# A change to a kernel

A Trainium2 kernel in raw Bass. Each change is traced through the code before it is run; then its result is given, and at the end why.

## The inputs

From the reference program:

~~~python
kernel_name = 'mk_gnn_preln_d2_gnn_r8_4a36c8'
~~~

The reference program's inputs, by name, type and shape:

~~~text
x: float32 [6250, 128]
src: int32 [100000]
dst: int32 [100000]
edge_type_16: int32 [100000]
L0_gnn_basis1: float32 [8, 128, 128]
L0_gnn_w_comp1: float32 [16, 8]
L0_gnn_loop_w1: float32 [128, 128]
L0_gnn_bias1: float32 [128]
L0_gnn_basis2: float32 [8, 128, 128]
L0_gnn_w_comp2: float32 [16, 8]
L0_gnn_loop_w2: float32 [128, 128]
L0_gnn_bias2: float32 [128]
L1_gnn_W1: float32 [128, 128]
L1_gnn_a1_src: float32 [4, 32]
L1_gnn_a1_dst: float32 [4, 32]
L1_gnn_b1: float32 [128]
L1_gnn_g1: float32 [128]
L1_gnn_beta1: float32 [128]
L1_gnn_W2: float32 [128, 128]
L1_gnn_a2_src: float32 [4, 32]
L1_gnn_a2_dst: float32 [4, 32]
L1_gnn_b2: float32 [128]
L1_gnn_g2: float32 [128]
L1_gnn_beta2: float32 [128]
~~~

## The kernel

This version passes the check below. Parts that the changes do not touch are left out, as marked.

~~~python
import concourse.bass as bass
from concourse import mybir
from contextlib import ExitStack
N = 6250
E = 100000
D = 128
NR = 16
NBAS = 8
P = 128
NW = 49
NPAD = NW * P
LASTROWS = N - (NW - 1) * P
RF = 112
TPR = 7
RL = TPR * P
NT = RF * TPR
NS = 832
NG = -(-E // P)
NGS = NG + NW - 1
# ... lines 20 to 28 stand in the diff
EVERY = 9
NK = (NS - 1 - FIRST) // EVERY + 1
# ... lines 31 to 33 left out
NSG = 16
BIG = 1.0e30
# ... lines 36 to 38 left out
HW = NW // 2
SLOW_STORES = (24, 30)
# ... lines 41 to 46 stand in the diff
NB = len(CLOSE) + 1
LASTK = CLOSE[-1][2]
WEIGHTS = {b + 1 + i: (j, i) for j, (b, _, _) in enumerate(CLOSE) for i in range(14)}
# ... lines 50 to 57 left out
NPAIR = (NW + 1) // 2
# ... lines 59 to 62 left out
def counted(text, first=1):
    return {name: first + i for i, name in enumerate(text.split())}
CONST = counted("ones zero ident iota identb hm0 hm1 hm2 hm3 hm negs ios tri sli")
# ... lines 66 to 76 stand in the diff
               " dcs pf pb als dx ff ll cl fe ep ee sc")
PREP = counted("tran0 tran1 tran2 ald0 tran3 ald1 tran4 ald2 tran5 ald3 tran6 ald4 tran7 ald5 ald6 ald7 dcr ft cc mt far")
A3V = counted("a0 r0 a1 r1 a2 LL AC0 AC1 AC2 AC3 AC4 AC5 AC6 AC7")
ACP = 52 * CW // 8
# ... lines 81 to 83 left out
    def __init__(self, sem, names, base=0):
        self.sem, self.names, self.base, self.n = sem, names, base, base
    def at(self, name, turn=0):
        return self.base + turn * len(self.names) + self.names[name]
# ... lines 88 to 91 left out
def build(nc, I, out, dbg=None):
    f32 = mybir.dt.float32
    i32 = mybir.dt.int32
# ... lines 95 to 99 left out
    with ctx:
        def sb(name, shape, dt=f32):
            return ctx.enter_context(nc.sbuf_tensor(name, shape, dt))
        def sem(name):
            return ctx.enter_context(nc.semaphore(name))
        Tt = [nc.dram_tensor(f"Ttab{l}", [NR * NROW, D], f32).ap() for l in range(2)]
        T2 = [nc.dram_tensor(f"Gtab{l}", [NROW, 132], f32).ap() for l in range(2)]
        X1D = nc.dram_tensor("X1D", [NROW, D], f32).ap()
# ... lines 108 to 116 stand in the diff
        IL = sb("IL", [P, NS])
        OFF = sb("OFF", [1, NS], i32)
# ... lines 119 to 133 stand in the diff
        ab = sb("ab", [P, 2, 8])
        gcol = sb("gcol", [P, 2, 3])
# ... lines 136 to 142 stand in the diff
        rstd = sb("rstd", [P, NW])
# ... lines 144 to 151 stand in the diff
        FF = sb("FF", [1, 132])
        PF = sb("PF", [1, 132])
        PB = sb("PB", [1, 132])
        ST = sb("ST", [1, 132])
        SB = sb("SB", [1, 132])
        left = sb("left", [1, 1], i32)
        CC = sb("CC", [1, 2, P])
# ... lines 159 to 165 stand in the diff
        mix_par = [sem(f"mix_params{l}") for l in range(2)]
        first_params, params = sem("first_params"), sem("params")
# ... lines 168 to 172 left out
        stats, scaled, stat_root = sem("layer_stats"), sem("layer_scale"), sem("layer_root")
        flagv, flagp = Steps(sem("flag_vector"), FLAGV), sem("flag_sum")
        ranked, sorted_ = sem("ranked"), sem("sorted")
        s_const, s_ready, s_row, s_rank, s_sc, s_back = (sem(f"sort_{n}") for n in ("const", "ready", "row", "rank", "scatter", "back"))
        tv, ta = Steps(sem("tables_vector"), TABV), Steps(sem("tables_scalar"), TABA)
        tp, tg = Steps(sem("tables_tensor"), TABP), Steps(sem("tables_gpsimd"), TABG)
        hn_made, hn_turned, hT_made = sem("hn_made"), sem("hn_turned"), sem("hT_made")
        row_mm, row_a, row_v, row_self = sem("row_products"), sem("row_evicted_scalar"), sem("row_evicted_vector"), sem("row_self")
# ... lines 181 to 187 stand in the diff
        out_norm = sem("out_norm")
        px, xw_made = sem("out_products"), sem("out_evicted")
# ... lines 190 to 192 left out
        rest_done = sem("rest_done")
        late = sem("late_cleared")
# ... lines 195 to 197 left out
        gat_mm, gat_add, gat_scale = sem("gat_products"), sem("gat_added"), sem("gat_scaled")
        endv, end_exp = Steps(sem("end_vector"), ENDV), sem("end_exp")
        o_sum, tail_clear = sem("end_weighed"), sem("tail_cleared")
        o_turned, ot_made, bst_made = sem("end_turned"), sem("end_transposed"), sem("bn_stats")
        bnv, bn_root = Steps(sem("bn_vector"), BNV), sem("bn_root")
        elu_parts, elu_made = sem("elu_parts"), sem("elu_made")
        pr_mm, pr_a, pr_v, t2_sem = sem("project_products"), sem("project_scalar"), sem("project_vector"), sem("t2")
        x3_sem = [sem(f"x3_{g}") for g in range(4)]
        y_turned, y_made, out_sem = sem("out_turned"), sem("out_summed"), sem("out")
        OFT, TIX = TIL[0:1, :], TIL[64:65, :].bitcast(mybir.dt.uint16)[:, 0:NS]
        XW, AC = XA[:, 0:52 * CW], XA[:, 52 * CW:2 * 52 * CW]
        xa2 = XA[:, :].rearrange("p (x c) -> p x c", x=2)
        hn, hT = H[:, 0:2, :], H[:, 2:4, :]
        acw = AC[:, :].rearrange("p (w c) -> p w c", c=CW)
        xww = XW[:, :].rearrange("p (w c) -> p w c", c=CW)
# ... lines 213 to 220 stand in the diff
        share = st6[:, :, :].rearrange("p w k -> p (w k)")[:, 0:NW * 4].rearrange("p (w h) -> p w h", h=4)
        wgt = GID[:, 0:2 * 52 * 4].bitcast(f32).rearrange("p (a e) -> p a e", a=2)
        part = H[:, :, :].rearrange("p (x k) f -> p x k f", x=2)
        wci = wc[:, :, :].rearrange("p a b -> p (a b)").bitcast(i32)
        WIN, RSTW = wci[0:1, 0:NKP], wci[0:1, NKP:NKP + NW]
        flat = [Gr[0:RF, k * RL:(k + 1) * RL] for k in range(9)]
        fsi, fdi, fri, fni = [x.bitcast(i32) for x in flat[0:4]]
        dF, sF, gF, lF, tF = flat[4:9]
        small = Gr[0:RF, 9 * RL:9 * RL + 64]
        iosS = Gr[:, 9 * RL + 64:9 * RL + 64 + NS]
# ... lines 231 to 248 stand in the diff
        RSTA, RSTD = (CC[0:1, k, 0:NW].bitcast(i32) for k in range(2))
        ODX, RSTX = SB[0:1, 0:NKP].bitcast(i32), CC[0:1, 0, NW:2 * NW].bitcast(i32)
# ... lines 251 to 264 left out
        TB = [Sr[:, (j + 1) * 2048:(j + 2) * 2048] for j in range(3)]
        X0 = Sr[:, SRR * P:SRR * P + NW * P]
        x3 = X0.rearrange("p (w f) -> p w f", f=P)
# ... lines 268 to 274 stand in the diff
        REST = E - (RF - 1) * RL
        MIX_BANK = (0, 2, 3, 4)
# ... lines 277 to 282 left out
        def v3(t):
            return t.rearrange("p (h s) -> p h s", h=4)
# ... lines 285 to 297 left out
        def registers(e, name, n):
            return [e.alloc_register(f"{name}_{j}") for j in range(n)]
        def off(e, reg, top):
            return e.snap(reg, min_val=0, max_val=top)
        TBV = []
        for u in range(NW + NTURN):
            TBV.append((TBV[u - 3] if u >= 3 else 0) + (32 if u in SLOW_STORES else 16))
        def wait_store(e, u):
# ... lines 306 to 311 stand in the diff
            return [make(k) for k in range(k0, k0 + TAIL)]
        def finish(x):
            for _ in x:
                pass
        def rank(e):
            flagged = e.alloc_register("unsorted")
            e.reg_load(flagged, flag[0:1, 0:1])
            with e.If_ne(flagged, 0):
# ... lines 320 to 324 left out
                def one_row(r):
                    e.sem_inc(s_ready, 1)
# ... lines 327 to 350 left out
                e.sem_inc(s_rank, 1)
            e.nop().then_inc(ranked, 1)
        def rows(e):
            flagged = e.alloc_register("unsorted")
            e.reg_load(flagged, flag[0:1, 0:1])
            with e.If_ne(flagged, 0):
                with e.Fori(0, RF - 1) as r:
                    e.wait_ge(s_ready, 1)
                    e.sem_clear(s_ready)
                    e.dma_start(f_db.bitcast(i32), i_dst[bass.ds(r * RL, RL)].partition_broadcast(RF)).then_inc(s_row, 16)
                e.wait_ge(s_ready, 1)
                e.sem_clear(s_ready)
                e.dma_start(f_db[:, 0:REST].bitcast(i32), i_dst[(RF - 1) * RL:E].partition_broadcast(RF)).then_inc(s_row, 16)
        def reorder(e):
            flagged = e.alloc_register("unsorted")
            e.reg_load(flagged, flag[0:1, 0:1])
            with e.If_ne(flagged, 0):
# ... lines 368 to 374 left out
                e.sem_inc(s_const, 1)
                e.wait_ge(s_rank, 1)
                with e.Fori(0, RL) as j:
# ... lines 378 to 380 left out
                    for k in range(3):
                        e.indirect_dma_start(out=SRT[k][0:RF * RL, :], out_offset=bass.IndirectOffsetOnAxis(ap=f_one[:, 0:1], axis=0),
                                             in_=f_one[:, 1 + k:2 + k], in_offset=None).then_inc(s_sc, 16)
                    e.drain()
                e.dma_start(SRT[1][RF * RL:RF * RL + 1, :], fdi[RF - 1:RF, RL - 1:RL]).then_inc(s_sc, 16)
# ... lines 386 to 516 left out
        def turn_parts(e, k, to):
            rows, sums = (parts_of(k)[:, x, :] for x in range(2))
# ... lines 519 to 532 left out
        def tables_vector(e):
            def then(ins, name):
                tv.done(ins, name)
            def after(name):
                e.wait_ge(tv.sem, tv.at(name))
            e.wait_ge(sorted_, 1)
            then(e.tensor_copy(dF, fdi), "dF")
            then(e.tensor_copy(sF, fsi), "sF")
# ... lines 541 to 556 left out
            e.wait_ge(tp.sem, tp.at("rp"))
# ... lines 558 to 570 left out
            for b in range(TPR):
                if b:
                    after(f"pm{b - 1}")
                then(e.tensor_scalar(out=selt, in0=iosS[0:RF, :], scalar1=cs[:, b:b + 1], scalar2=None, op0=ALU.is_ge), f"sel{b}")
                after(f"sel{b}")
# ... lines 576 to 591 stand in the diff
            yield
            e.wait_ge(const, CONST["sli"])
            then(e.tensor_scalar(out=slh, in0=sli, scalar1=6, scalar2=6, op0=ALU.arith_shift_right, op1=ALU.arith_shift_left), "slh")
            after("slh")
            then(e.tensor_copy(slk[:, 0:TPR], slh), "slk")
            then(e.tensor_scalar(out=sli, in0=sli, scalar1=TG - 1, scalar2=None, op0=ALU.bitwise_and), "sli")
            after("sli")
            then(e.tensor_copy(slb[:, 0:TPR], sli), "slb")
            then(e.tensor_scalar(out=wbi, in0=wb, scalar1=1024.0, scalar2=None, op0=ALU.add), "wbi")
            after("wbi")
            then(e.tensor_scalar(out=wbi, in0=wbi, scalar1=7, scalar2=7, op0=ALU.arith_shift_right, op1=ALU.arith_shift_left), "wbs")
            after("wbs")
            then(e.tensor_copy(wb2[:, 0:7], wbi), "wb2")
            then(e.tensor_scalar(out=wbf, in0=wb, scalar1=1024.0, scalar2=None, op0=ALU.add), "wbf")
            after("wbf")
            then(e.tensor_tensor(wb2[:, 7:14], wbf, wb2[:, 0:7], ALU.subtract), "wb2l")
# ... lines 608 to 610 left out
            for h in range(2):
# ... lines 612 to 615 left out
                e.wait_ge(ta.sem, ta.at(f"dst{h}"))
# ... lines 617 to 619 left out
            for h in range(2):
                e.wait_ge(ta.sem, ta.at(f"oft{h}"))
# ... lines 622 to 657 left out
            then(e.tensor_copy(RSTW, PWK[:, 0:NW]), "rstw")
            then(e.tensor_scalar(out=RSTA, in0=PWK[:, 0:NW], scalar1=float(CW), scalar2=None, op0=ALU.mult), "rsta")
# ... lines 660 to 665 stand in the diff
            then(e.memset(CONT[:, :], -BIG), "cont0")
            e.wait_ge(ta.sem, ta.at("kl1"))
            then(e.tensor_tensor(PFR[:, :], PBR[:, :], DST[0:1, :], ALU.not_equal), "pfr")
            after("cont0")
            then(e.tensor_tensor(CONT[:, 1:NS], PBR[:, 0:NS - 1], DST[0:1, 1:NS], ALU.not_equal), "cont1")
# ... lines 671 to 679 stand in the diff
                    then(e.tensor_scalar(out=ab[:, l, 4 * k:4 * k + 4], in0=hm[:, :], scalar1=acol[:, l, k:k + 1], scalar2=None, op0=ALU.mult), f"{n}{l}")
                yield
        def onward_vector(e, k, wregs):
            u = NW + k
            if k % 8 == 0:
                e.wait_ge(tv.sem, tv.at("rstd"))
# ... lines 686 to 699 left out
        def outward_vector(e, k, wregs, xregs):
# ... lines 701 to 710 left out
            e.scalar_tensor_tensor(
                out=XT[k % 3], in0=AC[:, bass.ds(off(e, wregs[k % 8], 50 * CW), P)], scalar=0.0,
                in1=X0[:, bass.ds(off(e, xregs[k % 8], (NW - 1) * P), P)], op0=ALU.max, op1=ALU.add).then_inc(x1_made, 1)
            yield
            e.wait_ge(x1_made, k + 1)
            e.bn_stats(st6[:, j, :], XT[k % 3]).then_inc(out_norm, 1)
            e.wait_ge(out_norm, 2 * k + 1)
            e.bn_aggr(mv[:, j, :], st6[:, j, :]).then_inc(out_norm, 1)
            e.wait_ge(out_norm, 2 * k + 2)
            e.tensor_scalar(out=rstd[:, j:j + 1], in0=mv[:, j, 1:2], scalar1=EPS, scalar2=None, op0=ALU.add).then_inc(out_var, 1)
# ... lines 721 to 733 left out
        def vector(e):
# ... lines 735 to 738 left out
            e.memset(acw[:, NW - 1, 0:D], 0.0).then_inc(ready, 1)
            for t, v in ((fsi, 0), (fri, 0)):
                e.memset(t, v).then_inc(ready, 1)
            e.wait_ge(const, CONST["ident"])
            mixv.done(e.tensor_reduce(out=mkb, in_=ident[:, :].rearrange("p (b h) -> p b h", b=NBAS), axis=AX, op=ALU.add), "mkb")
# ... lines 744 to 750 stand in the diff
                e.wait_ge(mixv.sem, mixv.at(f"w{l}"))
                mixv.done(e.tensor_reduce(out=wcb[l], in_=w3, axis=AX, op=ALU.add), f"c{l}")
                e.wait_ge(mixv.sem, mixv.at(f"c{l}"))
                mixv.done(e.tensor_tensor(wdg[l].rearrange("p (r h) -> p r h", h=16), wcb[l].unsqueeze(2).to_broadcast([P, NR, 16]),
                                          mkh.unsqueeze(1).to_broadcast([P, NR, 16]), ALU.mult), f"wdg{l}")
# ... lines 756 to 764 stand in the diff
                e.tensor_scalar(out=rstd[:, sl], in0=mv[:, sl, 1], scalar1=EPS, scalar2=None, op0=ALU.add).then_inc(scaled, 1)
            def scale(g):
# ... lines 767 to 770 left out
                e.scalar_tensor_tensor(out=nb[:, sl], in0=mv[:, sl, 0], scalar=-1.0, in1=rstd[:, sl], op0=ALU.mult, op1=ALU.mult).then_inc(scaled, 1)
# ... lines 772 to 776 left out
            flagv.done(e.tensor_copy(dF, fdi), "dF")
# ... lines 778 to 788 left out
            for w in range(-1, NW):
# ... lines 790 to 793 left out
                for k in (1, 3):
# ... lines 795 to 797 left out
                    e.tensor_copy(TB[w % 3][:, k * 512:(k + 1) * 512], B[k][:, :]).then_inc(row_v, 1)
# ... lines 799 to 801 left out
                e.tensor_tensor(acw[:, w, 0:D], B[4][:, 0:P], rb[0][:, :], ALU.add).then_inc(row_v, 1)
# ... lines 803 to 810 left out
            for L in range(2):
                if L == 0:
                    e.wait_ge(params, PARAMS)
                    e.wait_ge(tv.sem, tv.at("rstd"))
                    e.wait_ge(row_v, 3 * NW)
                    e.wait_ge(tg.sem, tg.at("of31"))
                    e.wait_ge(ta.sem, ta.at("oft1"))
# ... lines 818 to 878 left out
                e.nop().then_inc(rest_done, 1)
            e.memset(pen[:, :], -BIG).then_inc(late, 1)
            e.memset(FF[:, :], -BIG).then_inc(late, 1)
# ... lines 882 to 887 stand in the diff
            T = L * NC
            adv = xww[:, 0:NW, 132:136]
# ... lines 890 to 896 stand in the diff
            av(e.tensor_copy(a3w[:, 0:NW, 0, :], adv), "a0")
            e.wait_ge(a3v.sem, a3v.at("a0", L))
            av(e.tensor_tensor(art[0], adv, a3w[:, 0:NW, 0, :], ALU.subtract), "r0")
# ... lines 900 to 906 left out
            e.wait_ge(tv.sem, tv.at("rows"))
            e.wait_ge(ta.sem, ta.at("wx1"))
            def prep(c):
                t = T + c
                c0 = c * CH
                def then(ins, name):
                    pv.done(ins, name, t)
                def after(name, back=0):
# ... lines 915 to 921 stand in the diff
                    if k < 8:
                        for s in range(c0 + 4 * k, c0 + 4 * k + 4):
                            e.tensor_scalar(out=sel(s), in0=iota[:, :], scalar1=DL[:, s:s + 1], scalar2=None,
# ... lines 925 to 933 left out
                e.wait_ge(pa.sem, pa.at("dx", t))
# ... lines 935 to 991 left out
                then(e.tensor_tensor(zz[:, 0, :], zz[:, 0, :], zz[:, 1, :], ALU.subtract), "sb")
# ... lines 993 to 1138 left out
            e.bn_stats(acw[:, NW - 1, P:P + 6], acw[:, NW - 1, 0:LASTROWS]).then_inc(bst_made, 1)
# ... lines 1140 to 1154 left out
            for k in range(1, len(CK) + 2):
# ... lines 1156 to 1164 left out
                if L == 0:
                    for q in range(a // 2, (b + 1) // 2):
                        if q not in PAIRS_A:
                            w0, w1 = 2 * q, min(2 * q + 2, NW)
                            e.wait_ge(pr_mm, q + 1)
                            e.tensor_copy(XW[:, w0 * CW:w1 * CW], B[q % 8][:, 0:(w1 - w0) * CW]).then_inc(pr_v, 1)
# ... lines 1171 to 1175 left out
        def tables_scalar(e):
            def then(ins, name):
                ta.done(ins, name)
            def half(name, dst, h, width=P):
                e.wait_ge(tp.sem, tp.at(f"{name}{h}"))
                then(e.copy(dst[:, hsl[h]], B[7][0:width, 0:HS]), f"{name}{h}")
            for _ in range(17):
                yield
            for k, (b0, b1) in enumerate(((0, 4), (4, TPR))):
                e.wait_ge(tp.sem, tp.at(f"gid{k}"))
# ... lines 1186 to 1194 left out
            for h in range(2):
                e.wait_ge(tp.sem, tp.at(f"oft{h}"))
                then(e.copy(TIL[0:64, hsl[h]], B[7][0:64, 0:HS]), f"oft{h}")
# ... lines 1198 to 1207 stand in the diff
            yield
            half("il", IL, 1)
            yield
            e.wait_ge(tv.sem, tv.at("rstd"))
# ... lines 1212 to 1220 left out
        def onward_scalar(e, k, aregs, dregs):
            u = NW + k
            if k % 8 == 0:
                e.wait_ge(tv.sem, tv.at("rstd"))
# ... lines 1225 to 1229 left out
            e.activation(hn[:, u % 2, :], AC[:, bass.ds(off(e, aregs[k % 8], 50 * CW), P)], ACT.Relu).then_inc(hn_made, 1)
            yield
            yield
            for i in range(5):
                if i < 4:
# ... lines 1235 to 1237 left out
                    e.copy(TB[u % 3][:, i * 512:(i + 1) * 512], B[3 + (5 * k + i) % 2][:, :]).then_inc(row_a, 1)
                else:
                    e.wait_ge(row_a, 2 * NW + 4 * k + 4)
                    wait_store(e, u - 1)
                    e.dma_start(rows_of(1, bass.ds(off(e, dregs[k % 8], NPAD), P)), TB[u % 3]).then_inc(tb_sem[u % 3], 16)
                yield
        def outward_scalar(e, k, aregs, dregs):
# ... lines 1245 to 1255 left out
            e.dma_start(X1D[bass.ds(rd, P), :], XT[k % 3]).then_inc(x1_sem[k % 3], 16)
# ... lines 1257 to 1261 left out
            e.activation(hn[:, j, :], XT[k % 3], ACT.Relu, bias=nb[:, j:j + 1], scale=rstd[:, j:j + 1]).then_inc(hn_made, 1)
# ... lines 1263 to 1267 left out
            e.copy(XW[:, bass.ds(off(e, aregs[k % 8], NW * CW), CW)], B[3 + k % 2][:, 0:CW]).then_inc(xw_made, 1)
            if k >= 3:
                e.wait_ge(tg_sem[k % 3], 16 * (k // 3))
            e.copy(STG[k % 3], B[3 + k % 2][:, 0:132]).then_inc(xw_made, 1)
# ... lines 1272 to 1275 left out
            e.dma_start(T2[0][bass.ds(off(e, dregs[k % 8], NPAD), P), :], STG[k % 3]).then_inc(tg_sem[k % 3], 16)
            yield
        apos = {"add": 0, "self": 0}
        def scalar(e):
# ... lines 1280 to 1298 left out
            def normed(u):
# ... lines 1300 to 1303 left out
                e.activation(hn[:, u % 2, :], acw[:, u, 0:D], ACT.Relu, bias=nb[:, u:u + 1], scale=rstd[:, u:u + 1]).then_inc(hn_made, 1)
# ... lines 1305 to 1311 left out
            e.wait_ge(mixv.sem, mixv.at("c0"))
            normed(0)
            normed(1)
            for w in range(NW):
                for k in (0, 2):
# ... lines 1317 to 1321 left out
                    e.copy(TB[w % 3][:, k * 512:(k + 1) * 512], B[k][:, :]).then_inc(row_a, 1)
# ... lines 1323 to 1362 left out
            for L in range(2):
                gat_scalar(e, L, (aregs, dregs))
# ... lines 1365 to 1375 stand in the diff
                    e.wait_ge(pp.sem, pp.at(name, t - back))
                def vector_done(name, back=0):
                    e.wait_ge(pv.sem, pv.at(name, t - back))
                for k in range(12):
                    g = k - 1
                    if 0 <= g < 8:
                        o = ((c0 + 4 * g) % SR) * P
                        e.wait_ge(sel_made, L * NS + c0 + 4 * g + 4)
# ... lines 1384 to 1389 left out
                    if 0 <= g < 8:
# ... lines 1391 to 1395 left out
                        then(e.copy(sts[:, g % 2, :], B[3 + g % 2][:, 0:256].bitcast(bf16)), f"evac{g}")
# ... lines 1397 to 1409 stand in the diff
                    vector_done("s1", 1)
                then(e.copy(dx[:, :], B[6][:, 0:2 * P]), "dx")
# ... lines 1412 to 1445 left out
            def turned_rows(k):
                n = L * NTURN + k
                if n == 0:
                    e.wait_ge(tv.sem, tv.at("rstd"))
# ... lines 1450 to 1479 left out
            for k in range(len(CK) + 2):
# ... lines 1481 to 1491 left out
                if k >= 2 and L == 0:
                    for q in PAIRS_A:
                        if q // 2 == k - 2:
                            e.wait_ge(pr_mm, q + 1)
                            e.copy(XW[:, 2 * q * CW:(2 * q + 2) * CW], B[q % 8][:, 0:2 * CW]).then_inc(pr_a, 1)
        def tables_tensor(e):
            def then(ins, name):
                tp.done(ins, name)
            def select(name, parts, free, *made):
                for h in range(2):
                    for s_, event in (*made, free):
                        e.wait_ge(s_.sem, s_.at(event))
                    n = 0
                    for lhs in parts:
                        for b in range(TPR):
                            n += 1
                            mm = e.matmul(B[7][:, 0:HS], lhs(b), Pm[:, b, h * HS:(h + 1) * HS], start=n == 1, stop=n == TPR * len(parts))
                    then(mm, f"{name}{h}")
                    free = (ta, f"{name}0")
                    yield
            def f3(x):
                return lambda b: flat3(x)[:, b, :]
# ... lines 1514 to 1518 left out
            e.wait_ge(tv.sem, tv.at("cin"))
# ... lines 1520 to 1522 left out
            e.wait_ge(tv.sem, tv.at("gid"))
            e.wait_ge(mixa, 8)
            for k, (b0, b1) in enumerate(((0, 4), (4, TPR))):
                if k:
                    e.wait_ge(ta.sem, ta.at("gid0"))
# ... lines 1528 to 1533 left out
            for h in range(2):
                if h:
                    e.wait_ge(tv.sem, tv.at("il0"))
                else:
                    e.wait_ge(ta.sem, ta.at("dst1"))
                    e.wait_ge(tv.sem, tv.at("wb2l"))
# ... lines 1540 to 1543 left out
                yield
            yield from select("oft", [lambda b: slk[:, b:b + 1].to_broadcast([RF, P]), lambda b: slb[:, b:b + 1].to_broadcast([RF, P])],
# ... lines 1546 to 1553 stand in the diff
            yield
            for l in range(2):
                e.wait_ge(ta.sem, ta.at("wx0" if l else "kl1"))
                then(e.transpose(B[7][:, 0:P], wx[l][:, 0:P], ident[:, :]), f"wt{l}")
                e.wait_ge(ta.sem, ta.at(f"wt{l}"))
                e.wait_ge(tv.sem, tv.at(f"ad{l}"))
                then(e.matmul(B[7][:, 0:8], wt[:, l, :], ab[:, l, :], start=True, stop=True), f"wx{l}")
                yield
        def turned(e, u):
# ... lines 1563 to 1565 left out
            e.transpose(B[5 + u % 2][:, 0:P], hn[:, u % 2, :], ident[:, :]).then_inc(hn_turned, 1)
        def onward_tensor(e, k):
# ... lines 1568 to 1571 left out
            for i in range(5):
# ... lines 1573 to 1587 left out
                else:
                    e.matmul(B[bk][:, 0:P], hT[:, u % 2, :], lw[1][:, :], start=True, stop=True).then_inc(row_mm, 1)
                yield
        def outward_tensor(e, k):
# ... lines 1592 to 1602 left out
            if k == 0:
                e.wait_ge(ta.sem, ta.at("wx0"))
            e.matmul(B[3 + k % 2][:, 0:CW], hT[:, u % 2, :], wx[0][:, :], start=True, stop=True).then_inc(px, 1)
            yield
            yield
        def tensor(e):
            pregs = [registers(e, f"t{k}", 16) for k in range(2)]
            kregs = [registers(e, f"tile{k}", 16) for k in range(2)]
            def mix(l, k):
                half, c = k // 2, k % 2
# ... lines 1613 to 1665 left out
                    e.wait_ge(ta.sem, ta.at("oft1"))
# ... lines 1667 to 1706 left out
        def gat_tensor(e, L, pregs):
# ... lines 1708 to 1711 left out
            def prep(c):
                t = T + c
                c0 = c * CH
                def then(ins, name):
                    pp.done(ins, name, t)
# ... lines 1717 to 1840 left out
        def gpsimd(e):
# ... lines 1842 to 1868 left out
            for l in range(2):
                n = str(l + 1)
                for dst, src in ((lw[l][:, :], I["L0_gnn_loop_w" + n]), (rb[l][:, :], row(I["L0_gnn_bias" + n])),
# ... lines 1872 to 1876 left out
                    e.dma_start(dst, src).then_inc(params, 16)
# ... lines 1878 to 1880 left out
            e.memset(XW[:, 50 * CW:52 * CW], 0.0).then_inc(tail_clear, 1)
            tg.done(e.memset(AC[:, NW * CW:52 * CW], 0.0), "ac")
            e.wait_ge(tv.sem, tv.at("cs"))
            tg.done(e.affine_select(out=small[:, 62:63], in_=ones[0:RF, 0:1], compare_op=ALU.not_equal, fill=BIG, base=-(RF - 1),
                                    pattern=[[0, 1]], channel_multiplier=1), "lastsel")
            for h in range(2):
                e.wait_ge(tv.sem, tv.at(f"il{h}"))
                tg.done(e.tensor_scalar(out=PBR[0:1, hsl[h]], in0=IL[0:1, hsl[h]], scalar1=float(NW), scalar2=None, op0=ALU.min), f"pb{h}")
                e.wait_ge(tg.sem, tg.at(f"pb{h}"))
                tg.done(e.tensor_scalar(out=OFF[0:1, hsl[h]], in0=PBR[0:1, hsl[h]], scalar1=float(CW), scalar2=None, op0=ALU.mult), f"off{h}")
                tg.done(e.tensor_scalar(out=OF3[0:1, hsl[h]], in0=PBR[0:1, hsl[h]], scalar1=12.0, scalar2=None, op0=ALU.mult), f"of3{h}")
            for L in range(2):
                if L == 0:
                    for u in range(NW - 3, NW):
                        wait_store(e, u)
                    e.wait_ge(ta.sem, ta.at("oft1"))
                    e.wait_ge(tv.sem, tv.at("dl1"))
                else:
                    e.wait_ge(rest_done, 1)
                for sn in range(NG):
                    n = L * NG + sn
                    if n >= NSG:
                        wait_gather(e, n - NSG)
                    back = sn - TG + NS - NT
                    if back >= 0:
                        e.wait_ge(slot_mm, L * NS + back + 1)
                    e.indirect_dma_start(
                        out=Gr[:, (sn + 1) % TG * P:((sn + 1) % TG + 1) * P], out_offset=None, in_=Tt[L][:, :],
                        in_offset=bass.IndirectOffsetOnAxis(ap=GID[:, sn:sn + 1], axis=0)).then_inc(gat[n % NSG], 16)
            for L in range(2):
# ... lines 1911 to 1928 stand in the diff
                    g = G3(c, 0, 128)[:, 8 * k:8 * k + 8, :].rearrange("p s (h f) -> p s h f", h=4)
                    w = G3(c, 128, 132)[:, 8 * k:8 * k + 8, :].unsqueeze(3).to_broadcast([P, 8, 4, 32])
                    e.tensor_tensor(g, g, w, ALU.mult).then_inc(wei_g, 1)
        def relay(e, L):
            for t in range(NG):
                wait_gather(e, L * NG + t)
# ... lines 1935 to 1941 stand in the diff
                e.dma_start(t[RF - 1:RF, 0:r], src[o + (RF - 1) * RL:E].rearrange("(p j) -> p j", p=1)).then_inc(sem_, 16)
            def x_load(k):
                e.dma_start(acw[:, k * XC:(k + 1) * XC, 0:D], I["x"][k * XC * P:(k + 1) * XC * P, :].rearrange("(w p) f -> p w f", p=P)).then_inc(x_sem[k], 16)
# ... lines 1945 to 1948 left out
            e.dma_start(lw[0][:, :], I["L0_gnn_loop_w1"]).then_inc(first_params, 16)
# ... lines 1950 to 1953 left out
            e.dma_start(acw[0:LASTROWS, NW - 1, 0:D], I["x"][(NW - 1) * P:N, :]).then_inc(x_sem[3], 16)
# ... lines 1955 to 1959 left out
            for w in range(NW):
                e.wait_ge(row_a, 2 * w + 2)
                e.wait_ge(row_v, 3 * w + 2)
                e.dma_start(rows_of(0, slice(w * P, (w + 1) * P)), TB[w % 3]).then_inc(tb_sem[w % 3], 16)
# ... lines 1964 to 1966 left out
                if w in SLOW_STORES:
                    l = SLOW_STORES.index(w)
                    e.dma_start(rows_of(l, slice(NPAD, NROW)), TB[0]).then_inc(tb_sem[0], 16)
            relay(e, 0)
            e.wait_ge(tv.sem, tv.at("rstd"))
            rest(e, rest_store, "rs")
            e.wait_ge(rest_done, 1)
            e.dma_start(x3[:, 0:NW - 1, :], I["x"][0:(NW - 1) * P, :].rearrange("(w p) f -> p w f", p=P)).then_inc(x2_sem, 16)
            e.wait_ge(x0_clear, 1)
# ... lines 1976 to 1987 stand in the diff
                e.dma_start(XS[:, w0:w1, :], X1D[w0 * P:w1 * P].rearrange("(w p) f -> p w f", p=P)).then_inc(x3_sem[g], 16)
            for k, (a, b) in enumerate(CK):
# ... lines 1990 to 1998 left out
        def _(e):
            vector(e)
        @block.scalar
        def _(e):
            scalar(e)
        @block.tensor
        def _(e):
            tensor(e)
        @block.gpsimd
        def _(e):
            gpsimd(e)
        @block.sync
        def _(e):
# ... lines 2012 to 2030 left out
~~~

## The check

Each version is built for the chip and then run in the instruction-level simulator with its race detector on. The run must end, and the outputs must be finite and agree with the reference within bounds. A version can fail by a data race, a semaphore race, a deadlock, NaN or inf, wrong values, a read of memory that it has not written, or a refusal by the build. The simulator fills memory that was never written with NaN and refuses most reads of bytes that still belong to an earlier tile.

## Change 1, to the kernel above

~~~diff
--- before.py
+++ after.py
@@ -20,9 +20,12 @@
 CH = 32
 NC = NS // CH
 CW = 136
-GR = 96
+GR = 64
 SR = 64
 TG = 64
+TW = 132
+TQ = 4
+NTQ = 8
 SRR = 15
 NROW = NPAD + P
 FIRST = 96
@@ -41,6 +44,7 @@
 RGCN_BANKS = ((0, 1, 2), (0, 1, 2, 7))
 PARAMS = 224
 XC = 16
+NST = 33
 SG = 8
 CLOSE = ((239, 0, 17), (399, 17, 34), (558, 34, 52), (668, 52, 64))
 PLACES = (0, 3, 6, 9, 16, 19, 22, 25)
@@ -66,11 +70,11 @@
 FLAGV = counted("dF tF lF sum flag")
 MIXV = counted("mkb mkh w0 c0 wdg0 w1 c1 wdg1")
 TABV = counted("dF sF gF tF lF wf0 wf1 wff nwc cin rs ce cs wb cemax " + " ".join(f"sel{b} pm{b}" for b in range(TPR)) +
-               " ti0 th0 tl0 ti1 th1 tl1 lb gid slh slk sli slb wbi wbs wb2 wbf wb2l il0 dl0 il1 dl1 ofs0 tix0 ofs1 tix1"
+               " ti0 th0 tl0 lb gid slh slk sli slb wbi wbs wb2 wbf wb2l il0 dl0 il1 dl1 ofs0 tix0 ofs1 tix1"
                " av avc cnt0 cnt ge pwk pwk1 win win1 win2 ord owr odr odx left pwl rstw rsta rstx rstd"
-               " cont0 pfr cont1 cont pbr rows as0 ad0 as1 ad1")
-TABA = counted("gid0 gid1 dst0 dst1 oft0 oft1 src0 src1 il0 il1 kl0 kl1 wt0 wx0 wt1 wx1")
-TABP = counted("rp gid0 gid1 dst0 dst1 w0 w1 oft0 oft1 src0 src1 il0 il1 kl0 kl1 wt0 wx0 wt1 wx1")
+               " src cont0 pfr cont1 cont pbr rows as0 ad0 as1 ad1")
+TABA = counted("gid0 gid1 dst0 dst1 oft0 oft1 il0 il1 kl0 kl1 wt0 wx0 wt1 wx1")
+TABP = counted("rp gid0 gid1 dst0 dst1 w0 w1 oft0 oft1 il0 il1 kl0 kl1 wt0 wx0 wt1 wx1")
 TABG = counted("ac lastsel pb0 off0 of30 pb1 off1 of31")
 PREV = counted("ad ne pF pm pL s1 s2 s7 s6 c9 c8 ta tb R tc td te tz m1 m2 z1 mi lz sb")
 PREA = counted("cast0 cast1 cast2 evac0 cast3 evac1 cast4 evac2 cast5 evac3 cast6 evac4 cast7 evac5 evac6 evac7"
@@ -108,9 +112,9 @@
         Wd = [nc.dram_tensor(f"Wrel{l}", [NR, P, P], f32).ap() for l in range(2)]
         SRT = [nc.dram_tensor(f"sorted{k}", [RF * RL + 1, 1], i32).ap() for k in range(3)]
         XA = sb("XA", [P, 2 * 52 * CW])
-        Gr = sb("Gr", [P, GR * CW])
+        Gr = sb("Gr", [P, GR * CW + TG * TW])
         Sr = sb("Sr", [P, SR * P])
-        SRC = sb("SRC", [P, NS], i32)
+        SRC = sb("SRC", [P, NT], i32)
         GID = sb("GID", [P, NS], i32)
         DL = sb("DL", [P, NS])
         DST = sb("DST", [P, NS])
@@ -119,15 +123,14 @@
         TIL = sb("TIL", [P, NS], i32)
         OF3 = sb("OF3", [1, NS], i32)
         flag = sb("flag", [1, 1], i32)
-        CONT = sb("CONT", [1, NS + 1])
-        PFR = sb("PFR", [1, NS])
-        PBR = sb("PBR", [1, NS])
+        ROWS = sb("ROWS", [96, NS + 1])
         ident = sb("ident", [P, P])
         iota = sb("iota", [P, P])
         ones = sb("ones", [P, P])
         negs = sb("negs", [1, 4])
         H = sb("H", [P, 4, P])
-        lw = [sb(f"lw{l}", [P, P]) for l in range(2)]
+        lwp = [sb(f"lw{l}", [P, P + (1 if l == 0 else 0)]) for l in range(2)]
+        lw, pen = [x[:, 0:P] for x in lwp], lwp[0][:, 0:129]
         rb = [sb(f"rb{l}", [P, P]) for l in range(2)]
         wx = [sb(f"wx{l}", [P, CW]) for l in range(2)]
         wt = sb("wt", [P, 2, P])
@@ -136,7 +139,7 @@
         acol = sb("acol", [P, 2, 2])
         hm = sb("hm", [P, 4])
         wc = sb("wc", [P, 2, NR * NBAS])
-        st6 = sb("st6", [P, NW, 6])
+        st6 = sb("st6", [P, NST, 6])
         bmv = sb("bmv", [P, 2])
         bsc = sb("bsc", [P, 5])
         mv = sb("mv", [P, NW, 2])
@@ -144,8 +147,6 @@
         nb = sb("nb", [P, NW])
         identb = sb("identb", [P, P], bf16)
         A3 = sb("A3", [P, 50 * 12], bf16)
-        ar = sb("ar", [P, 2, NW * 4])
-        pen = sb("pen", [P, 129])
         cols = sb("cols", [P, 2])
         scs = sb("scs", [P, 4])
         LL = sb("LL", [1, 132])
@@ -159,7 +160,7 @@
         r2 = sb("r2", [1, 2, 4])
         l2 = sb("l2", [1, 2, 4])
         fa = sb("fa", [1, 4])
-        hold = sb("hold", [P, 4 * RL + 48])
+        hold = sb("hold", [P, 2048])
         B = [ctx.enter_context(nc.psum_tensor(f"B{i}", [P, 512], f32)) for i in range(8)]
         const, ready = sem("const"), sem("cleared")
         flat_dst, flat_sem = sem("flat_dst"), sem("flat")
@@ -181,7 +182,9 @@
         tb_sem = [sem(f"tb{j}") for j in range(3)]
         gat = [sem(f"gather{i}") for i in range(NSG)]
         built_v = sem("selection_made")
-        landed = [sem(f"landed{l}") for l in range(2)]
+        landed = [sem(f"landed{l}") for l in range(4)]
+        tiles = [[sem(f"tiles{l}_{i}") for i in range(NTQ)] for l in range(2)]
+        spread = [sem(f"spread{i}") for i in range(NSG)]
         slot_mm, slot_add = sem("slot_products"), sem("slot_added")
         x2_sem, x0_clear = sem("x2"), sem("x0_cleared")
         x1_made, out_var, out_root, out_nb = sem("x1_made"), sem("out_var"), sem("out_root"), sem("out_scale")
@@ -213,8 +216,11 @@
         sbf = hold[:, 0:512].bitcast(bf16).rearrange("p (i e) -> p i e", i=2)
         sts = hold[:, 512:1024].bitcast(bf16).rearrange("p (i e) -> p i e", i=2)
         FB, MM, zz, dc = (hold[:, 1024 + 256 * k:1280 + 256 * k].rearrange("p (i e) -> p i e", i=2) for k in range(4))
-        dx = hold[:, 2048:2304]
-        penF, penL, ads = (hold[:, 2304 + 128 * k:2432 + 128 * k] for k in range(3))
+        dx = DST[:, 0:256]
+        penF, penL, ads = (DST[:, 256 + 128 * k:384 + 128 * k] for k in range(3))
+        CONT, PBK, PFK = ROWS[0:1, :], ROWS[32:33, 0:NS], ROWS[64:65, 0:NS]
+        PBR, PFR = XW[0:1, 4096:4096 + NS], XW[0:1, 4096 + NS:4096 + 2 * NS]
+        TILES = Gr[:, GR * CW:GR * CW + TG * TW]
         rl = Gr[:, NPAD:NPAD + 2048].rearrange("p (i j e) -> p i j e", i=2, j=2)
         fin = GID[:, 0:4 * 52 * 4].bitcast(f32).rearrange("p (k e) -> p k e", k=2)
         largest = wt[:, :, :].rearrange("p a b -> p (a b)")[:, 0:NW * 4].rearrange("p (w h) -> p w h", h=4)
@@ -231,18 +237,20 @@
         tri = Gr[0:RF, 9 * RL + 64 + NS:9 * RL + 64 + NS + RF]
         selt = Gr[0:RF, 9 * RL + 64 + NS + RF:9 * RL + 64 + 2 * NS + RF]
         Pm = Gr[0:RF, 10000:10000 + TPR * NS // 2].bitcast(bf16).rearrange("p (b s) -> p b s", b=TPR)
-        spb = [hold[0:RF, k * (RL // 2):(k + 1) * (RL // 2)].bitcast(bf16) for k in range(6)]
-        spi = hold[0:RF, 3 * RL:4 * RL].bitcast(i32)
-        wbi = hold[0:RF, 4 * RL:4 * RL + 7].bitcast(i32)
-        wbf = hold[0:RF, 4 * RL + 7:4 * RL + 14]
-        wb2 = hold[0:RF, 4 * RL + 14:4 * RL + 28].bitcast(bf16)
-        slb = hold[0:RF, 4 * RL + 28:4 * RL + 32].bitcast(bf16)
-        sli = hold[0:RF, 4 * RL + 32:4 * RL + 39].bitcast(i32)
-        slh = hold[0:RF, 4 * RL + 39:4 * RL + 46].bitcast(i32)
+        EB = 10000 + TPR * NS // 2
+        spb = [Gr[0:RF, EB + k * (RL // 2):EB + (k + 1) * (RL // 2)].bitcast(bf16) for k in range(3)]
+        EI = EB + 3 * RL // 2
+        spi = Gr[0:RF, EI:EI + RL].bitcast(i32)
+        wbi = Gr[0:RF, EI + RL:EI + RL + 7].bitcast(i32)
+        wbf = Gr[0:RF, EI + RL + 7:EI + RL + 14]
+        wb2 = Gr[0:RF, EI + RL + 14:EI + RL + 28].bitcast(bf16)
+        slb = Gr[0:RF, EI + RL + 28:EI + RL + 32].bitcast(bf16)
+        sli = Gr[0:RF, EI + RL + 32:EI + RL + 39].bitcast(i32)
+        slh = Gr[0:RF, EI + RL + 39:EI + RL + 46].bitcast(i32)
         slk = small[:, 0:4].bitcast(bf16)
         wfi, wff = small[:, 0:14].bitcast(i32), small[:, 14:28]
         cin, cs, ce, wb, nwc = (small[:, 28 + 7 * k:35 + 7 * k] for k in range(5))
-        lb = spb[4]
+        lb = spb[2]
         gid3 = GID[:, 0:NT].rearrange("p (t b) -> p b t", b=TPR)
         AV, CNT, PWK = SB[0:1, 0:NKP], ST[0:1, 0:NKP + 1], LL[0:1, 0:NKP]
         ORD, OWR, ODR = (x[0:1, 0:NKP].bitcast(i32) for x in (FF, PF, PB))
@@ -268,7 +276,7 @@
         XT = [Gr[:, TG * P + j * P:TG * P + (j + 1) * P] for j in range(3)]
         STG = [Gr[:, (TG + 3) * P + j * 132:(TG + 3) * P + (j + 1) * 132] for j in range(3)]
         a3w = A3[:, :].rearrange("p (w k h) -> p w k h", k=3, h=4)
-        art = [ar[:, k, :].rearrange("p (w h) -> p w h", h=4) for k in range(2)]
+        art = [GID[:, k * 4 * NW:(k + 1) * 4 * NW].bitcast(f32).rearrange("p (w h) -> p w h", h=4) for k in range(2)]
         OT = Gr[:, 0:NPAD]
         XS = Sr[:, 0:NW * P].rearrange("p (w f) -> p w f", f=P)
         i_dst = I["dst"]
@@ -306,6 +314,10 @@
             e.wait_ge(tb_sem[u % 3], TBV[u])
         def wait_gather(e, n):
             e.wait_ge(gat[n % NSG], 16 * (n // NSG + 1))
+        def wait_tiles(e, L, g):
+            e.wait_ge(tiles[L][g % NTQ], 16 * TQ * (g // NTQ) + 16 * min(TQ, NG - TQ * g))
+        def wait_spread(e, n):
+            e.wait_ge(spread[n % NSG], 16 * (n // NSG + 1))
         def wait_root(e, sem_, k):
             e.wait_ge(sem_, k)
         def turns_of(k0, make):
@@ -576,16 +588,15 @@
                 then(e.scalar_tensor_tensor(out=Pm[:, b, :], in0=iosS[0:RF, :], scalar=ce[:, b:b + 1], in1=selt,
                                             op0=ALU.is_lt, op1=ALU.mult), f"pm{b}")
                 yield
-            for k, (src_i, src_f) in enumerate(((fdi, dF), (fsi, sF))):
-                if k:
-                    after("tl0")
-                then(e.tensor_scalar(out=spi, in0=src_i, scalar1=7, scalar2=7, op0=ALU.arith_shift_right, op1=ALU.arith_shift_left), f"ti{k}")
-                yield
-                after(f"ti{k}")
-                then(e.tensor_copy(spb[2 * k], spi), f"th{k}")
-                after(f"th{k}")
-                then(e.tensor_tensor(spb[2 * k + 1], src_f, spb[2 * k], ALU.subtract), f"tl{k}")
-                yield
+            then(e.tensor_scalar(out=spi, in0=fdi, scalar1=7, scalar2=7, op0=ALU.arith_shift_right, op1=ALU.arith_shift_left), "ti0")
+            yield
+            after("ti0")
+            then(e.tensor_copy(spb[0], spi), "th0")
+            after("th0")
+            then(e.tensor_tensor(spb[1], dF, spb[0], ALU.subtract), "tl0")
+            yield
+            yield
+            yield
             then(e.tensor_copy(lb, lF), "lb")
             then(e.scalar_tensor_tensor(out=gF, in0=sF, scalar=float(NR), in1=gF, op0=ALU.mult, op1=ALU.add), "gid")
             yield
@@ -660,6 +671,8 @@
             then(e.tensor_scalar(out=RSTX, in0=PWK[:, 0:NW], scalar1=float(NW - 1), scalar2=float(P), op0=ALU.min, op1=ALU.mult), "rstx")
             then(e.tensor_scalar(out=RSTD, in0=PWK[:, 0:NW], scalar1=float(P), scalar2=None, op0=ALU.mult), "rstd")
             yield "early"
+            e.wait_ge(ta.sem, ta.at("gid1"))
+            then(e.tensor_scalar(out=SRC[:, :], in0=GID[:, 0:NT], scalar1=4, scalar2=None, op0=ALU.arith_shift_right), "src")
             for _ in range(5):
                 yield
             after("rstd")
@@ -671,9 +684,9 @@
             after("cont1")
             then(e.tensor_scalar(out=CONT[:, 1:NS], in0=CONT[:, 1:NS], scalar1=-BIG, scalar2=None, op0=ALU.mult), "cont")
             after("cont")
-            then(e.scalar_tensor_tensor(out=PBR[:, :], in0=PFR[:, :], scalar=-BIG, in1=CONT[:, 1:NS + 1], op0=ALU.mult, op1=ALU.add), "pbr")
+            then(e.scalar_tensor_tensor(out=PBK[:, :], in0=PFR[:, :], scalar=-BIG, in1=CONT[:, 1:NS + 1], op0=ALU.mult, op1=ALU.add), "pbr")
             after("pbr")
-            then(e.scalar_tensor_tensor(out=PFR[:, :], in0=PFR[:, :], scalar=-BIG, in1=CONT[:, 0:NS], op0=ALU.mult, op1=ALU.add), "rows")
+            then(e.scalar_tensor_tensor(out=PFK[:, :], in0=PFR[:, :], scalar=-BIG, in1=CONT[:, 0:NS], op0=ALU.mult, op1=ALU.add), "rows")
             e.wait_ge(const, CONST["hm"])
             for l in range(2):
                 for k, n in enumerate(("as", "ad")):
@@ -744,7 +757,7 @@
             mixv.done(e.tensor_reduce(out=mkh, in_=ident[:, :].rearrange("p (b h) -> p h b", b=NBAS), axis=AX, op=ALU.add), "mkh")
             e.wait_ge(mixv.sem, mixv.at("mkh"))
             for l in range(2):
-                w3 = (hn[:, 0, :], pen[:, 0:P])[l].rearrange("p (r b) -> p r b", b=NBAS)
+                w3 = (hn[:, 0, :], TB[2][:, 1920:2048])[l].rearrange("p (r b) -> p r b", b=NBAS)
                 e.wait_ge(mix_par[l], 32)
                 mixv.done(e.tensor_tensor(w3, wc[:, l, :].rearrange("p (r b) -> p r b", b=NBAS),
                                           mkb.unsqueeze(1).to_broadcast([P, NR, NBAS]), ALU.mult), f"w{l}")
@@ -756,9 +769,9 @@
             def measure(w):
                 if w % XC == 0:
                     e.wait_ge(x_sem[w // XC], 16)
-                e.bn_stats(st6[:, w, :], acw[:, w, 0:D]).then_inc(stats, 1)
+                e.bn_stats(st6[:, w % NST, :], acw[:, w, 0:D]).then_inc(stats, 1)
                 e.wait_ge(stats, 2 * w + 1)
-                e.bn_aggr(mv[:, w, :], st6[:, w, :]).then_inc(stats, 1)
+                e.bn_aggr(mv[:, w, :], st6[:, w % NST, :]).then_inc(stats, 1)
             def variance(g):
                 sl = slice(SG * g, min(SG * g + SG, NW))
                 e.wait_ge(stats, 2 * sl.stop)
@@ -882,6 +895,7 @@
             e.memset(PF[:, :], -BIG).then_inc(late, 1)
             e.memset(PB[:, :], -BIG).then_inc(late, 1)
             e.memset(A3[:, :], 0.0).then_inc(late, 1)
+            e.tensor_scalar(out=OFT, in0=OFT, scalar1=TW / P, scalar2=None, op0=ALU.mult).then_inc(late, 1)
             for L in range(2):
                 gat_vector(e, L, vregs, (wregs, xregs))
         def gat_vector(e, L, vregs, turns):
@@ -890,7 +904,7 @@
             def av(ins, name):
                 a3v.done(ins, name, L)
             if L == 0:
-                e.wait_ge(late, 5)
+                e.wait_ge(late, 6)
             else:
                 e.wait_ge(pr_a, len(PAIRS_A))
                 e.wait_ge(pr_v, NPAIR - len(PAIRS_A))
@@ -915,7 +929,7 @@
                     e.wait_ge(pv.sem, pv.at(name, t - back))
                 for k in range(12):
                     if c == 0 and k < 8:
-                        wait_gather(e, 2 * NG + L * NGS + 3 * k)
+                        wait_spread(e, L * NGS + 3 * k)
                         if L and k == 0:
                             e.wait_ge(elu_parts, 26 * L)
                         av(e.memset(AC[:, k * ACP:(k + 1) * ACP], 0.0), f"AC{k}")
@@ -1198,10 +1212,6 @@
                 yield
             yield
             yield "early"
-            half("src", SRC, 0)
-            yield
-            half("src", SRC, 1)
-            yield
             e.wait_ge(tg.sem, tg.at("of31"))
             e.wait_ge(tv.sem, tv.at("dl1"))
             half("il", IL, 0)
@@ -1365,11 +1375,11 @@
         def gat_scalar(e, L, wregs):
             T = L * NC
             if L == 0:
-                e.wait_ge(late, 5)
+                e.wait_ge(late, 6)
             def prep(c):
                 t = T + c
                 c0 = c * CH
-                n0 = 2 * NG + L * NGS + c0
+                end = (L * NGS) + min(c0 + CH, NGS)
                 def then(ins, name):
                     pa.done(ins, name, t)
                 def tensor_done(name, back=0):
@@ -1397,13 +1407,13 @@
                     yield
                 if t:
                     tensor_done("dcr", 1)
-                then(e.copy(v3(dc[:, 0, :]), DST[:, c0:c0 + CH].unsqueeze(1).to_broadcast([P, 4, CH])), "dcs")
+                then(e.copy(v3(dc[:, 0, :]), DL[:, c0:c0 + CH].unsqueeze(1).to_broadcast([P, 4, CH])), "dcs")
                 if t:
                     vector_done("s6", 1)
-                then(e.copy(v3(PF[:, :])[:, :, 1:33], PFR[:, c0:c0 + CH].unsqueeze(1).to_broadcast([1, 4, CH])), "pf")
-                then(e.copy(v3(PB[:, :])[:, :, 0:32], PBR[:, c0:c0 + CH].unsqueeze(1).to_broadcast([1, 4, CH])), "pb")
-                for n in range(n0 + NSG, min(n0 + 2 * NSG, 2 * NG + (L + 1) * NGS)):
-                    wait_gather(e, n)
+                then(e.copy(v3(PF[:, :])[:, :, 1:33], PFK[:, c0:c0 + CH].unsqueeze(1).to_broadcast([1, 4, CH])), "pf")
+                then(e.copy(v3(PB[:, :])[:, :, 0:32], PBK[:, c0:c0 + CH].unsqueeze(1).to_broadcast([1, 4, CH])), "pb")
+                for n in range(end - NSG, end):
+                    wait_spread(e, n)
                 then(e.copy(v3(dc[:, 1, :]), G3(c, 128, 132).rearrange("p s h -> p h s")), "als")
                 tensor_done("dcr")
                 if t:
@@ -1546,8 +1556,7 @@
                               (tv, "il1"), (tv, "slb"))
             yield
             yield "early"
-            yield from select("src", [f3(spb[2]), f3(spb[3])], (ta, "oft1"), (tv, "tl1"))
-            yield from select("il", [f3(lb)], (ta, "src1"), (tv, "lb"))
+            yield from select("il", [f3(lb)], (ta, "oft1"), (tv, "lb"))
             for h in range(2):
                 e.wait_ge(ta.sem, ta.at("kl0" if h else "il1"))
                 then(e.matmul(B[7][0:1, 0:HS], ident[:, P - 1:P], DST[:, hsl[h]], start=True, stop=True), f"kl{h}")
@@ -1911,18 +1920,24 @@
                 T = L * NC
                 if L == 0:
                     e.wait_ge(rest_done, 2)
-                    e.wait_ge(ta.sem, ta.at("src1"))
+                    e.wait_ge(tv.sem, tv.at("src"))
                 else:
                     e.wait_ge(pr_mm, NPAIR)
                     e.wait_ge(t2_sem, 16 * len(STORED))
-                for s in range(NGS):
-                    n = 2 * NG + L * NGS + s
-                    wait_gather(e, n - NSG)
-                    if s >= GR:
-                        e.wait_ge(gat_mm, L * NS + s - GR + 1)
+                for t in range(NG):
+                    g = t // TQ
+                    if t % TQ == TQ - 1 and g:
+                        wait_tiles(e, L, g - 1)
+                        e.sem_inc(landed[2 + L], TQ)
+                    back = t - TG + NGS - NG
+                    if back >= 0:
+                        wait_spread(e, L * NGS + back)
                     e.indirect_dma_start(
-                        out=Gr[:, (s % GR) * CW:(s % GR) * CW + 132], out_offset=None, in_=T2[L][0:NPAD][:, :],
-                        in_offset=bass.IndirectOffsetOnAxis(ap=SRC[:, s:s + 1], axis=0)).then_inc(gat[n % NSG], 16)
+                        out=TILES[:, (t + 1) % TG * TW:((t + 1) % TG + 1) * TW], out_offset=None, in_=T2[L][0:NPAD][:, :],
+                        in_offset=bass.IndirectOffsetOnAxis(ap=SRC[:, t:t + 1], axis=0)).then_inc(tiles[L][g % NTQ], 16)
+                for g in range((NG + 1) // TQ - 1, -(-NG // TQ)):
+                    wait_tiles(e, L, g)
+                    e.sem_inc(landed[2 + L], min(TQ, NG - TQ * g))
                 c = NC - 1
                 e.wait_ge(pa.sem, pa.at("ee", T + c))
                 for k in range(1, 4):
@@ -1935,7 +1950,21 @@
                 e.sem_inc(landed[L], 1)
             for t in range(NG, NT):
                 e.sem_inc(landed[L], 1)
+        def to_slots(e, L, kregs, oregs):
+            for s in range(NGS):
+                n = L * NGS + s
+                if s % 16 == 0:
+                    e.reg_load(kregs, TIX[:, s:s + 16])
+                    e.reg_load(oregs, OFT[0:1, s:s + 16])
+                if n >= NSG:
+                    wait_spread(e, n - NSG)
+                if s >= GR:
+                    e.wait_ge(gat_mm, L * NS + s - GR + 1)
+                e.wait_ge(landed[2 + L], kregs[s % 16])
+                o = off(e, oregs[s % 16], (TG - 1) * TW)
+                e.dma_start(Gr[:, s % GR * CW:s % GR * CW + TW], TILES[:, bass.ds(o, TW)]).then_inc(spread[n % NSG], 16)
         def sync(e):
+            kregs, oregs = registers(e, "tile", 16), registers(e, "place", 16)
             def flat_load(t, name, o, sem_):
                 src, r = I[name], REST - o
                 e.dma_start(t[0:RF - 1, :], src[o:o + (RF - 1) * RL].rearrange("(p j) -> p j", j=RL)).then_inc(sem_, 16)
@@ -1976,12 +2005,17 @@
             e.dma_start(x3[0:LASTROWS, NW - 1, :], I["x"][(NW - 1) * P:N, :]).then_inc(x2_sem, 16)
             relay(e, 1)
             rest(e, rest2_store, "r2s")
+            e.wait_ge(rest_done, 2)
+            e.wait_ge(late, 6)
+            to_slots(e, 0, kregs, oregs)
             for w0, w1 in STORED:
                 q = (w1 + 1) // 2
                 if pairs_by_scalar(q):
                     e.wait_ge(pr_a, pairs_by_scalar(q))
                 e.wait_ge(pr_v, q - pairs_by_scalar(q))
                 e.dma_start(T2[1][0:NPAD].rearrange("(w p) c -> p w c", p=P)[:, w0:w1, :], xww[:, w0:w1, 0:132]).then_inc(t2_sem, 16)
+            e.wait_ge(pr_mm, NPAIR)
+            to_slots(e, 1, kregs, oregs)
             for g in range(4):
                 w0, w1 = 16 * g, min(16 * g + 16, NW)
                 e.wait_ge(gat_mm, 2 * NS)
~~~

### Trace

1. Hunks in order.
- Constants: GR 96→64, new TW=132, TQ=4, NTQ=8, NST=33.
- Step tables lose ti1/th1/tl1 and src0/src1; TABV gains src.
- Buffers: Gr widened, SRC cut to NT, CONT/PFR/PBR become ROWS, lw0 gets a column shared with pen, st6 shrinks, ar and pen go, hold shrinks.
- Semaphores: landed has 4, tiles 2x8, spread 16.
- Aliases: dx, penF, penL, ads in DST; PBR, PFR in XW; PBK, PFK in ROWS; TILES in Gr; spb and friends in Gr; art in GID.
- Code: wait_tiles, wait_spread, SRC from GID, w3 in TB[2], measure modulo NST, OFT rescaled, `late` 6, dcs from DL, gathers by tile, to_slots on sync.

2. Space. Gr: 8704+8448=17152 against 13056 floats, +16384 B. SRC −192, rows 2497→833 floats −6656, lw +4, st6 −384, ar −1568, pen −516, hold 3632→2048 floats −6336. Net +736 B per partition. The total is not formed here. Semaphores grow by 34.

3. Gr aliases. EB=10000+2912=12912, spb takes 1344, EI=14256, spi ends at 15152, sli and slh end at 15198, inside 17152. Pm ends at 12912, so nothing overlaps. RGCN gathers use 0:8192. TILES covers 8704:17152, but its first write follows `e.wait_ge(rest_done, 2)`. lb's last reader is the il select, which precedes kl, wx0 and the outward projections that fill T2. STG ends at 8972 and overlaps TILES; those bytes are stored into T2[0], which the gathers read behind the same wait. The full chain behind rest_done is left out.

4. Does `PBR, PFR = XW[0:1, 4096:...]` get overwritten early? It ends at 5760; `tail_clear` starts at 6800. XW is written by outward_scalar after px, and outward_tensor waits for ta "wx0", whose matmul waits for tv `ad0`. That is a count after "rows", so both PFR reads have completed. Earlier uses of XW in the left-out lines cannot be seen.

5. ROWS. The inputs PFR and CONT start at partition 0, outputs at 32 and 64. Two SBUF inputs in one quadrant avoid the hang the Trainium skill describes on its VectorE page. CONT has NS+1=833 columns and is memset whole; PBK and PFK are written over all 832.

6. pen over lw[0]: the memset runs after the RGCN layers, and vector has waited `row_v, 3 * NW`, so each self product of lw[0] is finished. Layer 1 uses lw[1]. The w3 bytes in TB[2], columns 1920:2048, are next overwritten by vector's k=3 copy at w=2, after the `c1` wait. Placement of mkb and wdg is left out.

7. st6: w=33 reuses row 0. Before it, vector waited stats>=2*32+1=65, which covers the aggregation of w=0. `share` needs 196 of 33*6=198 floats. That holds.

8. DST as scratch: its printed table readers are pfr, cont1 and the kl matmul, all before `late` reaches 6. Should equality of local destinations differ from equality of global ones? If DL is DST minus a per-slot base, as its use against iota indicates, equality inside one slot is unchanged; the computing line is left out. art in GID follows all RGCN gathers and the src shift, and wgt/fin come later in the layer.

9. SRC: GID holds src*16+rel, so `arith_shift_right` by 4 yields src. It waits for ta "gid1", and gpsimd waits for tv "src". NG=782 columns are used of 784. The TABV order puts src after rstd and before cont0, as issued. Vector keeps four yields; tensor and scalar each lose two after "early", with B[7] handed on by `(ta, "oft1")`.

10. tiles semaphores. Group g uses sem g%8, four DMAs. g=0: 64. g=8: 128; issued at t=32, by when groups up to 6 have been waited (t=31, g=7). The last, g=195: sem 3, 16*4*24+32=1568, matching 24 full groups plus two DMAs. No partial count is used.

11. landed[2+L]: t=7 adds group 0; t=779 adds group 193; the closing range(194,196) adds 4 and 2. Total 194*4+6=782.

12. Ring TILES. Tile t reuses the place of t−64, whose last slot is at most t−64+48=t−16, and `back` = t−64+830−782 = t−16. At t=16 gpsimd waits for spread 0, after group 2 was signalled at t=15. For t=4g+2, landed tiles reach t−7, while slot t−16 needs at most tile t−16. No cycle arises.

13. to_slots. OFT is a multiple of 128; times 1.03125 gives exact multiples of 132 in fp32. Sync waits `late, 6` before reg_load. The largest offset is 63*132=8316, plus 132 = 8448, the TILES width. The last load is s=816:832. Spread n waits n−16 on its own semaphore, so one DMA per semaphore is in flight. n=830 (L=1): sem 14, 832=16*52, after 51 in layer 0.

14. Gr ring of 64: s=64 waits gat_mm>=1. Scalar's als for chunk c waits the last 16 spreads, which imply the earlier 16 through sync's own wait. Chunk 25: 814..829. Chunk c needs only chunk c−2 consumed, compatible with prep one chunk ahead. Slots 830 and 831 hold finite slots 766 and 767. For L=1, sync waits `pr_mm, NPAIR` before overwriting Gr.

15. Can `kregs` exceed 782? relay also signals 782..783, so dummy tiles have thresholds 783 and 784. If every one of 48 window boundaries yields a slot, real tiles fill 830 slots and dummies take 830 and 831, outside NGS. If a boundary exactly at a tile edge yields none, slot 829 would name tile 782 and sync would stop. NS = NT+NW−1 exactly fits a fixed count, but the lines that form cs and ce are left out.

16. Weighing: no printed line gives a certain fault. The riskiest new access is the ring reuse in TILES, closed by `wait_spread(e, L * NGS + back)`; the residual risks are a trailing slot whose threshold passes 782, and the space total, which is not formed here. The forecast is that the version passes.

Verdict before the run: it passes the check (chance of passing: 66 in 100).

### Result

The version deadlocked.

~~~text
DeadlockException: Deadlock detected!
simulate(): machine quiescent with 12 timeline(s) still parked — deadlock:
  Core 0: DVE waits for PE, PE waits for DVE.
  The program has branches, so an instruction said to be still to come may never run.
  Core 0: DVE is stuck at I-142444 (FusedRegOps, just before kernel.py:855): slot_products (Sem199) is 59 and must be >= 60. PE I-67357 (Matmult, kernel.py:1689) would add 1, but comes 3 instructions after I-67348, where PE is stuck; 1604 more instructions would add to it.
  Core 0: PE is stuck at I-67348 (Matmult, kernel.py:1569): tables_vector (Sem132) is 72 and must be >= 80. DVE I-3291 (Memset, kernel.py:679) would add 1, but comes 91 instructions after I-142444, where DVE is stuck; 9 more instructions would add to it.
  Core 0: SP is stuck at I-119277 (EventSemaphore): gather11 (Sem157) is 64 and must be >= 80. PL I-104485 (DMACopy, kernel.py:1916) would add 16, but comes 1 instruction after I-104484, where PL is stuck; 93 more instructions would add to it.
  Core 0: PL is stuck at I-104484 (RegisterMove, just before kernel.py:1916): slot_products (Sem199) is 59 and must be >= 60. PE I-67357 (
~~~

## Trying a fix

DVE, just before line 855, needs slot_products 60 and has 59. PE, at line 1569, needs tables_vector 80 and has 72. Counting TABV gives 72 for "src" and 80 for "ad0", so the stuck matmul is "wx0"; line 679 is "cont0". After "early", `tables_tensor` formerly took two src turns, two il turns and one kl turn, reaching "wx0" on turn 6, as `tables_vector` reached "ad0". Removing src moved "wx0" to turn 4 but left `range(5)`. DVE therefore awaits a product queued behind PE's wait. SP and PL follow; PL's text is cut. Vector must likewise give up two turns. Mending its count restores the pairing with both shortened generators; padding tensor and scalar would need two places. Before "early", the replacement yields preserve the count.

~~~diff
--- before.py
+++ after.py
@@ -674,5 +674,5 @@
             e.wait_ge(ta.sem, ta.at("gid1"))
             then(e.tensor_scalar(out=SRC[:, :], in0=GID[:, 0:NT], scalar1=4, scalar2=None, op0=ALU.arith_shift_right), "src")
-            for _ in range(5):
+            for _ in range(3):
                 yield
             after("rstd")
~~~

With three yields, `ad0` is queued on turn 4, beside `wx0`, and `ad1` on turn 5, beside `wx1`; `kl1` precedes them on tensor turn 3. No buffer or semaphore count changes. Scalar's left-out kl lines likely keep the same pairing. The stop came before any tile gather or `to_slots`, so a fault there, such as a trailing `TIX` threshold above 782, may still appear. That leaves passing somewhat more likely than not. Chance of passing: 60 in 100.

The patched version passed the check.

The run confirms that `range(3)` ends the deadlock and that nothing behind it fails this check; it was not run on a chip. The patch cures the fault: it restores the pairing of turns, adds no wait, and gives up only two empty vector turns. Two bare `yield`s after "early" in both `tables_tensor` and `tables_scalar` look like another place to mend, not run. The scalar kl pairing rests on left-out lines, marked "likely".

## Why change 1 failed

The rule, from code and message: an engine waits in program order, so it must not wait for work that its partner has queued behind a wait which only work behind the first wait can satisfy. Before the change, two src turns, two il turns and one kl turn on the tensor side matched the five empty vector turns and kept consumer and producer in the same turn. The lines that step these generators are left out, so that the engines step them in matching places is inferred from the message and the passing run. A chip would hang likewise; the Trainium skill's hang page lists an unsatisfiable set of semaphore waits as a cause. Not run there.

The trace in hindsight. Step 9 went wrong. It wrote "Vector keeps four yields; tensor and scalar each lose two after "early"" and then closed with B[7]'s hand-over. The four belong to the rewritten `ti0`/`tl0` block, where added bare `yield`s keep the old count. The step thus held the imbalance after "early" in hand and assumed that it was harmless.

Setting the tensor wait on `ad0` beside the vector turn that issues it would have shown the consumer two turns ahead of its producer. Vector's slot wait in between stands in left-out lines and is known from the message. The padding yields in the earlier hunk were a printed sign that turn counts are matched across engines.

The cycle check of step 12 covers only the TILES ring. Step 16's list of residual risks leaves out the turn imbalance that step 9 had noted, and its forecast of a pass was false. The doubt of step 15, a threshold above 782, stands unchanged in the patched version, so its passing run did not meet it. The recounts of steps 2, 10 and 13 hold.

To carry over. When a change removes work from generators that several engines step in turn, recount the yields on every engine up to each cross-engine wait, and check that the producer's turn is not left behind a wait on the consumer.
